# Two-layer graph transformer over 128 graphs of 64 nodes

A Trainium2 kernel in raw Bass, and a series of changes to it. Each change is traced through the code, then its result is given.

The tokens are processed in 32 groups of 256, each group two tiles of 128 partitions, and layer 0 hands its result to layer 1 through `x2` in DRAM. Each engine runs its own queue of `step` calls, a software pipeline in which, in layer 0, attention for group g runs beside the feed-forward part of group `f` = g-1 and the late normalisation of group `e` = g-2. The tensor engine writes eight PSUM banks, the scalar and vector engines move results to SBUF as high and low parts, and the pool adds rows and takes inverse roots. Most hand-overs use a counted semaphore: `then_inc` on the producer and `wait_ge` at a count, usually worked out from the group and tile number.

## The inputs

The reference program's inputs, by name, type and shape:

~~~text
x: float32 [128, 64, 384]
adj: float32 [128, 64, 64]
L0_gnn_wq: float32 [384, 384]
L0_gnn_bq: float32 [384]
L0_gnn_wk: float32 [384, 384]
L0_gnn_bk: float32 [384]
L0_gnn_wv: float32 [384, 384]
L0_gnn_bv: float32 [384]
L0_gnn_wo: float32 [384, 384]
L0_gnn_bo: float32 [384]
L0_gnn_w1: float32 [384, 1536]
L0_gnn_b1: float32 [1536]
L0_gnn_w2: float32 [1536, 384]
L0_gnn_b2: float32 [384]
L0_gnn_alpha1: float32 [384]
L0_gnn_gamma1: float32 [384]
L0_gnn_alpha2: float32 [384]
L0_gnn_gamma2: float32 [384]
L1_gnn_Wq: float32 [384, 384]
L1_gnn_Wk: float32 [384, 384]
L1_gnn_Wv: float32 [384, 384]
L1_gnn_bv: float32 [384]
L1_gnn_Wo: float32 [384, 384]
L1_gnn_bo: float32 [384]
~~~

## The kernel

This version passes the check below. Parts that the changes do not touch are left out, as marked.

~~~python
from contextlib import ExitStack
import concourse.bass as bass
from concourse import mybir
F32 = mybir.dt.float32
F32R = mybir.dt.float32r
ALU = mybir.AluOpType
ACT = mybir.ActivationFunctionType
AX_X = mybir.AxisListType.X
P = 128
GRAPHS, NODES, D = 128, 64, 384
TOKENS = GRAPHS * NODES
TILES = 2
GROUP = TILES * P
GB = GROUP // NODES
NG = TOKENS // GROUP
KT = D // P
H0, H1 = 8, 12
DH0, DH1 = D // H0, D // H1
F = 1536
FC = F // P
FP = FC // 2
RING = 3
EPS_RMS, EPS_LN = 1e-6, 1e-5
ROOT = float(D) ** -0.5
# ... lines 25 to 36 left out
def wait(eng, sem, value):
    if not isinstance(value, int) or value > 0:
        eng.wait_ge(sem, value)
def layer0(nc, x, xT, adj, w, w_next, x2, shared):
    VW = DH0 + 1
    VE = H0 // 2 * VW
    with ExitStack() as ctx:
        def sb(name, shape, dt=F32):
            return ctx.enter_context(nc.sbuf_tensor(name, shape, dt))
        def sem(name):
            return ctx.enter_context(nc.semaphore(name))
        bank = [ctx.enter_context(nc.psum_tensor(f"a_bank{i}", [P, 512], F32)) for i in range(8)]
        A, B, ACC = bank[0:3], bank[3:6], bank[6:8]
        wide = {"wq": D, "wk": D, "wv": 2 * VE, "wo": D, "w1": F, "w2": D}
        tall = {n: FC if n == "w2" else KT for n in wide}
        W = {n: [sb(f"a_{n}_{s}", [P, tall[n], wide[n]], F32R) for s in ("hi", "lo")] for n in ("w1", "w2")}
# ... lines 53 to 71 left out
        STAGE_AT = sum(n for name, n in sizes[:[name for name, _ in sizes].index("q")])
# ... lines 73 to 113 left out
        SLOT = KT * 2 * shared["VE1"]
# ... lines 115 to 125 left out
        def stage(piece):
            return work[:, STAGE_AT + piece[6] * SLOT:STAGE_AT + piece[6] * SLOT + KT * piece[5]]
# ... lines 128 to 146 left out
        SECOND = (range(0, 8), range(8, 16), range(16, len(second)))
        N_CONST = 7 + len(rows) + 4
# ... lines 149 to 236 left out
        def _(pe):
# ... lines 238 to 241 left out
            def qk(g):
                wait(pe, xt_lo, g + 1)
                for u in range(3):
                    if isinstance(g, int) and g == 0:
                        pe.wait_ge(w_lo, 1 if u == 0 else 2)
                    if isinstance(g, int) and g == 1:
                        pe.wait_ge(*((q_done, u + 1) if u < 2 else (k_done, 1)))
                    elif not isinstance(g, int) or g > 1:
                        pe.wait_ge(silu_done, FP * (g - 1) - 2 + u)
# ... lines 251 to 257 left out
                    r.then_inc(qk_mm, 1)
            def values(g, t, ffn):
                if isinstance(g, int) and g == 0:
                    pe.wait_ge(w_lo, 3)
                if t == 0:
                    wait(pe, ctxt_lo, TILES * g)
                elif ffn:
                    pe.wait_ge(x1t_lo, TILES * (g - 1) + 1)
                out = B[2 if t == 0 else 0]
                for k in range(KT):
                    r = mm3(out[:, 0:2 * VE], [xt[j][:, k, t * P:(t + 1) * P] for j in range(2)],
                            [W["wv"][j][:, k, :] for j in range(2)], k == 0, k == KT - 1)
                r.then_inc(v_mm, 1)
            def scores(g, t, ffn):
                if t == 0:
                    pe.wait_ge(q_done, 2 * (g + 1))
                    pe.wait_ge(k_done, g + 1)
                    if ffn:
                        pe.wait_ge(x1t_lo, TILES * g)
                else:
                    pe.wait_ge(v_done, TILES * g + 1)
                out = B[1 + t]
                for k in range(KT):
                    b0, b1_, h = SPAN0[k]
                    for s in range(2):
                        n = TILES * t + s
                        r = pe.matmul(out[64 * s:64 * s + 64, h * NODES:(h + b1_ - b0) * NODES],
                                      q[:, k, n * NODES:(n + 1) * NODES],
                                      k_blocks[:, n, b0:b1_, :].rearrange("p b n -> p (b n)"),
                                      start=k == 0, stop=k == KT - 1, skip_group_check=True)
                r.then_inc(s_mm, 1)
            def turn_p(g, t):
                if t == 1:
                    pe.wait_ge(biased, TILES * (g + 1))
                if isinstance(g, int) and g == 0:
                    pe.wait_ge(const_loaded, 16 * N_CONST)
                pe.wait_ge(exp_done, TILES * g + t + 1)
                if t == 0:
                    pe.wait_ge(v_done, TILES * g + 2)
                for h in range(H0 // 2):
                    r = pe.transpose(B[2 * t][:, h * P:(h + 1) * P], prob[:, t, h * P:(h + 1) * P], ident[:])
                r.then_inc(pt_mm, 1)
            def pv(g, t):
                pe.wait_ge(pt_done, TILES * g + t + 1)
                if t == 1:
                    pe.wait_ge(pt_done, TILES * g + 1)
                pe.wait_ge(v_swapped[t], 32 * (g + 1))
                pe.wait_ge(v_kept, TILES * g + t + 1)
                if t == 0:
                    pe.wait_ge(biased, TILES * g + 1)
                out = B[1 - t]
                for h in range(H0 // 2):
                    for s in range(2):
                        n = TILES * t + s
                        vv = v_pairs[:, n, :].rearrange("p (r h c) -> p h r c", r=2, h=H0 // 2)[:, h]
                        r = pe.matmul(out[64 * s:64 * s + 64, h * 2 * VW:(h + 1) * 2 * VW].rearrange("p (r c) -> p r c", r=2),
                                      pt[:, t, h * P + 64 * s:h * P + 64 * s + 64], vv, start=True, stop=True,
                                      skip_group_check=True)
                r.then_inc(pv_mm, 1)
            def turn_ctx(g, t):
                pe.wait_ge(ctx_done, TILES * g + t + 1)
                if t == 1:
                    pe.wait_ge(pt_done, TILES * g + 2)
                for k in range(KT):
                    r = pe.transpose(B[1 + t][:, k * P:(k + 1) * P], ctxt[:, t, k * P:(k + 1) * P], ident[:])
                r.then_inc(ct_mm, 1)
# ... lines 324 to 333 left out
            def turn_x1(f, t):
# ... lines 335 to 337 left out
                r.then_inc(x1t_mm, 1)
            def ffn1(f, p, att):
                if isinstance(f, int) and f == 0 and p == 0:
                    pe.wait_ge(second_lo, len(second))
                if p == 0:
                    pe.wait_ge(x1t_lo, TILES * (f + 1))
                if p < 3 and att:
                    pe.wait_ge(*((q_done, 2 * (f + 1) + p + 1) if p < 2 else (k_done, f + 2)))
                else:
                    pe.wait_ge(silu_done, FP * f + p - 2)
                for s in range(2):
                    m = 2 * p + s
                    for k in range(KT):
                        r = mm3(A[p % 3][:, s * GROUP:(s + 1) * GROUP],
                                [W["w1"][j][:, k, m * P:(m + 1) * P] for j in range(2)],
                                [x1_t[j][:, k, :] for j in range(2)], k == 0, k == KT - 1)
                r.then_inc(f1_mm, 1)
            def ffn2(f, p):
                pe.wait_ge(hid_lo, FP * f + p + 1)
                if p == 0:
                    wait(pe, y2_done, TILES * f)
                for s in range(2):
                    for t in range(TILES):
                        c = s * GROUP + t * P
                        r = mm3(ACC[t][:, 0:D], [hid[j][:, p % RING, c:c + P] for j in range(2)],
                                [W["w2"][j][:, 2 * p + s, :] for j in range(2)],
                                p == 0 and s == 0, p == FP - 1 and s == 1)
                r.then_inc(f2_mm, 1)
            def step(g, att=True, ffn=True, more=True):
# ... lines 367 to 376 left out
                    ffn1(f, 0, att)
                    ffn1(f, 1, att)
                if att:
                    for t in range(TILES):
                        scores(g, t, ffn)
                if ffn:
                    ffn2(f, 0)
                    ffn1(f, 2, att)
                    ffn2(f, 1)
                    ffn1(f, 3, att)
                if att:
                    for t in range(TILES):
                        turn_p(g, t)
                if ffn:
                    ffn2(f, 2)
                if att:
                    for t in range(TILES):
                        pv(g, t)
                if ffn:
                    ffn1(f, 4, att)
                    ffn2(f, 3)
                if att:
                    for t in range(TILES):
                        turn_ctx(g, t)
# ... lines 401 to 415 left out
        def _(act):
# ... lines 417 to 426 left out
            def take_q(g):
                wait(act, s_mm, TILES * g)
                act.wait_ge(qk_mm, 3 * g + 1)
                for m in range(2):
                    r = act.activation(q[:, m, :], A[0][:, m * GROUP:(m + 1) * GROUP], ACT.Identity, bias=bq[:, m:m + 1])
                r.then_inc(q_done, 1)
                act.wait_ge(qk_mm, 3 * g + 2)
                act.activation(q[:, 2, :], A[1][:, 0:GROUP], ACT.Identity, bias=bq[:, 2:3])
                for b in range(*SPAN0[0][:2]):
                    r = act.activation(k_blocks[:, :, b, :], A[1][:, GROUP:2 * GROUP].rearrange("p (g n) -> p g n", g=GB),
                                       ACT.Identity, bias=kbias[:, b:b + 1], scale=mask[:, b:b + 1])
                r.then_inc(q_done, 1)
            def keep_v(g, t):
                a, b = TILES * t, TILES * t + 1
                act.wait_ge(v_done, TILES * g + t + 1)
                act.activation(v_pairs[0:64, a, 0:VE], v_nat[0:64, t, 0:VE], ACT.Copy)
                act.activation(v_pairs[64:P, b, VE:2 * VE], v_nat[64:P, t, VE:2 * VE], ACT.Copy).then_inc(v_kept, 1)
            def x1t_high(f, t):
                act.wait_ge(x1t_mm, TILES * f + t + 1)
                wait(act, f1_mm, FP * f)
                act.activation(x1_t[0][:, :, t * P:(t + 1) * P], B[t][:, 0:D].rearrange("p (k n) -> p k n", k=KT),
                               ACT.Copy).then_inc(x1t_hi, 1)
            def hidden(f, p):
                act.wait_ge(f1_mm, FP * f + p + 1)
                wait(act, hid_lo, FP * f + p - 1)
                for s in range(2):
                    m = 2 * p + s
                    r = act.activation(silu[:, p % 2, s * GROUP:(s + 1) * GROUP], A[p % 3][:, s * GROUP:(s + 1) * GROUP],
                                       ACT.Silu, bias=b1[:, m:m + 1])
                r.then_inc(silu_done, 1)
                act.wait_ge(silu_done, FP * f + p + 1)
                wait(act, f2_mm, FP * f + p + 1 - RING)
                act.activation(hid[0][:, p % RING, :], silu[:, p % 2, :], ACT.Copy).then_inc(hid_hi, 1)
            def exp(g, t):
                act.wait_ge(shifted, TILES * g + t + 1)
                act.activation(prob[:, t, :], prob[:, t, :], ACT.Exp).then_inc(exp_done, 1)
            def take_pt(g, t):
                act.wait_ge(pt_mm, TILES * g + t + 1)
                wait(act, pv_mm, TILES * (g - 1) + t + 1)
                act.activation(pt[:, t, :], B[2 * t][:, :], ACT.Copy).then_inc(pt_done, 1)
            def ctxt_high(g, t):
                act.wait_ge(ct_mm, TILES * g + t + 1)
                wait(act, o_mm, TILES * (g - 1) + t + 1)
                act.activation(ctx_t[0][:, t, :], B[1 + t][:, 0:D], ACT.Copy).then_inc(ctxt_hi, 1)
            def square(src, done, out, result, n, t, junk, bias=0.0):
                act.wait_ge(done, n)
                act.activation(junk, src[:, t, :], ACT.Square, bias=bias, scale=ROOT, accum_out=out[:, t:t + 1]).then_inc(result, 1)
            high(first[0], first_loaded[0], w_hi)
            split_x(0)
# ... lines 476 to 480 left out
            def step(g, att=True, ffn=True, late=True, more=True):
                f, e = g - 1, g - 2
                fresh = att and not ffn
                if att:
                    take_q(g)
                if ffn:
                    for t in range(TILES):
                        x1t_high(f, t)
                if late:
                    for t in range(TILES):
                        square(z, mean_done, ssq3, sq3_done, 2 * (e + 1), t, ctxt[:, t, :], bias=nmean_c[:, t:t + 1])
                if ffn:
                    hidden(f, 0)
                if att:
                    for t in range(TILES):
                        keep_v(g, t)
                if ffn:
                    hidden(f, 1)
                if fresh:
                    for i in SECOND[0]:
                        second_high(i)
                if att:
                    for t in range(TILES):
                        exp(g, t)
                if ffn:
                    hidden(f, 2)
                if att:
                    for t in range(TILES):
                        take_pt(g, t)
                if ffn:
                    hidden(f, 3)
                    hidden(f, 4)
                if att and more:
# ... lines 514 to 542 left out
        def _(dve):
# ... lines 544 to 572 left out
            def take_v(g, t):
                dve.wait_ge(v_mm, TILES * g + t + 1)
                wait(dve, v_swapped[t], 32 * g)
                wait(dve, v_kept, TILES * (g - 1) + t + 1)
                wait(dve, pv_mm, TILES * (g - 1) + t + 1)
                dve.tensor_tensor(v_nat[:, t, :], B[2 if t == 0 else 0][:, 0:2 * VE],
                                  bv[:].rearrange("p r h c -> p (r h c)"), ALU.add).then_inc(v_done, 1)
            def hidden_low(f, p):
                dve.wait_ge(hid_hi, FP * f + p + 1)
                dve.tensor_tensor(hid[1][:, p % RING, :], silu[:, p % 2, :], hid[0][:, p % RING, :].bitcast(F32),
                                  ALU.subtract).then_inc(hid_lo, 1)
            def soften(g, t):
                s = prob[:, t, :].rearrange("p (h n) -> p h n", h=H0)
                dve.wait_ge(s_mm, TILES * g + t + 1)
                if t == 0:
                    dve.wait_ge(adj_loaded, 16 * (g + 1))
                wait(dve, pt_mm, TILES * (g - 1) + t + 1)
                dve.scalar_tensor_tensor(out=s, in0=B[1 + t][:, :].rearrange("p (h n) -> p h n", h=H0), scalar=SCALE0,
                                         in1=adj_in[:, t, :].unsqueeze(1).broadcast_to([P, H0, NODES]),
                                         op0=ALU.mult, op1=ALU.add).then_inc(biased, 1)
                dve.wait_ge(biased, TILES * g + t + 1)
                dve.tensor_reduce(smax[:, t, :], s, AX_X, ALU.max).then_inc(maxed, 1)
                dve.wait_ge(maxed, TILES * g + t + 1)
                dve.tensor_tensor(s, s, smax[:, t, :].unsqueeze(2).broadcast_to([P, H0, NODES]),
                                  ALU.subtract).then_inc(shifted, 1)
            def take_ctx(g, t):
                o = B[1 - t][:, 0:2 * VE].rearrange("p (h c) -> p h c", c=VW)
                dve.wait_ge(pv_mm, TILES * g + t + 1)
                dve.reciprocal(rden[:, t, :], o[:, :, DH0]).then_inc(rden_done, 1)
                dve.wait_ge(rden_done, TILES * g + t + 1)
                wait(dve, ct_mm, TILES * (g - 1) + t + 1)
                dve.tensor_tensor(ctxt[:, t, :].rearrange("p (h c) -> p h c", h=H0), o[:, :, 0:DH0],
                                  rden[:, t, :].unsqueeze(2).broadcast_to([P, H0, DH0]), ALU.mult).then_inc(ctx_done, 1)
            def ctxt_low(g, t):
                dve.wait_ge(ctxt_hi, TILES * g + t + 1)
                dve.tensor_tensor(ctx_t[1][:, t, :], B[1 + t][:, 0:D], ctx_t[0][:, t, :].bitcast(F32),
                                  ALU.subtract).then_inc(ctxt_lo, 1)
# ... lines 610 to 620 left out
            def take_y2(f, t):
# ... lines 622 to 625 left out
                dve.tensor_tensor(z[:, t, :], ACC[t][:, 0:D], x1_b2[:, t, :], ALU.add).then_inc(y2_done, 1)
            def rms_norm(e):
                dve.wait_ge(rstd2_done, e + 1)
                for t in range(TILES):
                    dve.scalar_tensor_tensor(out=z[:, t, :], in0=z[:, t, :], scalar=rstd2[:, t:t + 1],
                                             in1=rows["alpha2"][:], op0=ALU.mult, op1=ALU.mult).then_inc(z_scaled, 1)
                dve.wait_ge(xres_done, e + 1)
                for t in range(TILES):
                    dve.wait_ge(z_scaled, TILES * e + t + 1)
                    dve.scalar_tensor_tensor(out=z[:, t, :], in0=z[:, t, :], scalar=1.0, in1=x_res[:, t, :], op0=ALU.mult,
                                             op1=ALU.add, accum_out=zsum[:, t:t + 1]).then_inc(z_done, 1)
                dve.wait_ge(z_done, TILES * (e + 1))
                dve.tensor_scalar(nmean[:], zsum[:], -1.0 / D, None, ALU.mult).then_inc(mean_done, 1)
                dve.tensor_scalar(nmean_c[:], zsum[:], -ROOT / D, None, ALU.mult).then_inc(mean_done, 1)
            def layer_norm(e):
                dve.wait_ge(rstd3_done, e + 1)
                for t in range(TILES):
                    dve.tensor_scalar(z[:, t, :], z[:, t, :], nmean[:, t:t + 1], rstd3[:, t:t + 1],
                                      ALU.add, ALU.mult).then_inc(x2_done, 1)
# ... lines 645 to 655 left out
            def step(g, att=True, ffn=True, late=True, more=True):
# ... lines 657 to 663 left out
                    for t in range(TILES):
                        take_v(g, t)
                elif ffn:
                    dve.wait_ge(o_mm, TILES * NG)
                    dve.memset(stage(third[2]), 0.0).then_inc(third_set, 1)
                if late:
                    layer_norm(e)
                if ffn:
                    hidden_low(f, 0)
                    hidden_low(f, 1)
                if fresh:
                    for i in SECOND[0]:
                        split_second(i)
                if att:
                    for t in range(TILES):
                        soften(g, t)
                if ffn:
                    hidden_low(f, 2)
                if ffn:
                    hidden_low(f, 3)
                if att:
                    for t in range(TILES):
                        take_ctx(g, t)
                if ffn:
                    hidden_low(f, 4)
                if att and more:
                    split_x(g + 1)
                if fresh:
                    for i in SECOND[1]:
# ... lines 693 to 706 left out
                elif ffn:
                    for i in range(4):
                        low(third[i], third_hi, i + 1, third_lo)
                if ffn:
                    for t in range(TILES):
                        take_y2(f, t)
                    rms_norm(f)
            step(0, ffn=False, late=False)
            step(1, late=False)
            with dve.Fori(2, NG - 1) as g:
                step(g)
            step(NG - 1, more=False)
            step(NG, att=False)
            step(NG + 1, att=False, ffn=False)
        @block.gpsimd
        def _(pool):
            pool.memset(half[:], -0.5).then_inc(half_set, 1)
            pool.memset(eps_rms[:], EPS_RMS).then_inc(half_set, 1)
            pool.memset(eps_ln[:], EPS_LN).then_inc(half_set, 1)
            pool.wait_ge(half_set, 3)
            pool.wait_ge(const_loaded, 16 * N_CONST)
            def add_row(tensor, row, t):
                return pool.tensor_tensor(tensor[:, t, :], tensor[:, t, :], rows[row][:], ALU.add)
            def bias_x(g):
                pool.wait_ge(x_loaded, 16 * (g + 1))
                for t in range(TILES):
                    r = add_row(x_bo, "bo", t)
                r.then_inc(xbo_done, 1)
            def bias_res(e):
                pool.wait_ge(res_loaded, 16 * (e + 1))
                for t in range(TILES):
                    r = add_row(x_res, "gamma2", t)
                r.then_inc(xres_done, 1)
            def root(g, mean_sq, ready, ms, ms_done, eps, out, done):
                pool.wait_ge(ready, TILES * (g + 1))
                pool.tensor_tensor(ms[:], mean_sq[:], eps[:], ALU.add).then_inc(ms_done, 1)
                pool.wait_ge(ms_done, g + 1)
                pool.tensor_tensor(out[:], ms[:], half[:], ALU.pow).then_inc(done, 1)
            def step(g, att=True, ffn=True, late=True, more=True):
                f, e = g - 1, g - 2
                if late:
                    root(e, ssq3, sq3_done, ms3, ms3_done, eps_ln, rstd3, rstd3_done)
                if ffn:
                    bias_res(f)
                if att:
                    bias_x(g)
                if att:
                    root(g, ssq1, sq1_done, ms1, ms1_done, eps_rms, rstd1, rstd1_done)
                    for t in range(TILES):
                        pool.wait_ge(x1_scaled, TILES * g + t + 1)
                        add_row(x1, "gamma1", t).then_inc(x1_done, 1)
                if ffn:
                    root(f, ssq2, sq2_done, ms2, ms2_done, eps_rms, rstd2, rstd2_done)
                if att:
                    for t in range(TILES):
                        pool.wait_ge(x1_done, TILES * g + t + 1)
                        wait(pool, y2_done, TILES * (g - 1) + t + 1)
                        pool.tensor_tensor(x1_b2[:, t, :], x1[:, t, :], rows["b2"][:], ALU.add).then_inc(x1b2_done, 1)
            step(0, ffn=False, late=False)
            step(1, late=False)
# ... lines 767 to 771 left out
def layer1(nc, x2, adj, out, shared):
    VW = DH1 + 1
    VE = H1 // 2 * VW
    S = H1 * NODES
    with ExitStack() as ctx:
        def sb(name, shape, dt=F32):
            return ctx.enter_context(nc.sbuf_tensor(name, shape, dt))
        def sem(name):
            return ctx.enter_context(nc.semaphore(name))
        one = [ctx.enter_context(nc.psum_tensor(f"b_bank{i}", [P, 512], F32)) for i in range(4)]
        two = [ctx.enter_context(nc.psum_tensor(f"b_banks{i}", [P, 1024], F32)) for i in range(2)]
        W = {n: shared["W"][n.lower()] for n in ("Wq", "Wk", "Wv", "Wo")}
# ... lines 784 to 786 left out
        x_in, res, y = sb("b_x", [P, TILES, D]), sb("b_res", [P, TILES, D]), sb("b_y", [P, TILES, D])
        adj_in, bias = sb("b_adj", [P, TILES, NODES]), sb("b_bias", [P, TILES, NODES])
        xt = [sb(f"b_xt_{s}", [P, KT, GROUP], F32R) for s in ("hi", "lo")]
        q = sb("b_q", [P, KT, GROUP])
        k_blocks = sb("b_k_blocks", [P, GB, NB1, NODES])
        v_nat, v_pairs = sb("b_v_nat", [P, TILES, 2 * VE]), sb("b_v_pairs", [P, GB, 2 * VE])
        prob, pt = sb("b_p", [P, TILES, S]), sb("b_pt", [P, TILES, S])
        ctxt = sb("b_ctx", [P, TILES, D])
        ctx_t = [sb(f"b_ctxt_{s}", [P, TILES, D], F32R) for s in ("hi", "lo")]
        smax, samax, rden = (sb(f"b_{n}", [P, TILES, H1]) for n in ("smax", "samax", "rden"))
        ysum, nmean, nmean_c, ssq = (sb(f"b_{n}", [P, TILES]) for n in ("ysum", "nmean", "nmean_c", "ssq"))
        var, rstd = sb("b_var", [P, TILES]), sb("b_rstd", [P, TILES])
        pairs_zeroed = sem("b_pairs_zeroed")
# ... lines 800 to 814 left out
        def _(sp):
# ... lines 816 to 833 left out
            load_adj(0)
            def step(g, front=True, back=True, late=True, more=True):
                if front and more:
                    load_x(g + 1)
                if late:
                    store(g - 2)
                if back:
                    load_res(g - 1)
                if front:
                    for t in range(TILES):
                        swap_v(g, t)
                    if more:
                        load_adj(g + 1)
# ... lines 847 to 855 left out
        def _(pe):
            def mm3(out, lhs, rhs, first, last):
                for n, (a, b) in enumerate(((0, 0), (1, 0), (0, 1))):
                    r = pe.matmul(out, lhs[a], rhs[b], start=first and n == 0, stop=last and n == 2)
                return r
            def turn_x(g, t):
                pe.wait_ge(x_loaded, 16 * (g + 1))
                wait(pe, k_done, g)
                for k in range(KT):
                    r = pe.transpose(one[1 + t][:, k * P:(k + 1) * P], x_in[:, t, k * P:(k + 1) * P], ident[:])
                r.then_inc(xt_mm, 1)
            def qk(g):
                pe.wait_ge(xt_lo, TILES * (g + 1))
                wait(pe, ctxt_lo, TILES * (g - 1))
                for u in range(3):
# ... lines 871 to 877 left out
                    r.then_inc(qk_mm, 1)
            def values(g, t):
                if t == 0:
                    wait(pe, y_done, TILES * (g - 1))
                else:
                    pe.wait_ge(q_done, 2 * g + 1)
                out = one[3 if t == 0 else 0]
                for k in range(KT):
                    r = mm3(out[:, 0:2 * VE], [xt[j][:, k, t * P:(t + 1) * P] for j in range(2)],
                            [W["Wv"][j][:, k, :] for j in range(2)], k == 0, k == KT - 1)
                r.then_inc(v_mm, 1)
            def scores(g, t, back):
                pe.wait_ge(q_done, 2 * (g + 1))
                pe.wait_ge(k_done, g + 1)
                if back:
                    pe.wait_ge(pt_done, TILES * (g - 1) + t + 1)
                for k in range(KT):
                    b0, b1_, h = SPAN1[k]
                    for s in range(2):
                        n = TILES * t + s
                        r = pe.matmul(two[t][64 * s:64 * s + 64, h * NODES:(h + b1_ - b0) * NODES],
                                      q[:, k, n * NODES:(n + 1) * NODES],
                                      k_blocks[:, n, b0:b1_, :].rearrange("p b n -> p (b n)"),
                                      start=True, stop=True, skip_group_check=True)
                r.then_inc(s_mm, 1)
            def turn_p(g, t):
                pe.wait_ge(exp_done, TILES * g + t + 1)
                if t == 0:
                    wait(pe, y_done, TILES * g)
                for h in range(H1 // 2):
                    r = pe.transpose(two[t][:, h * P:(h + 1) * P], prob[:, t, h * P:(h + 1) * P], ident[:])
                r.then_inc(pt_mm, 1)
            def pv(g, t, front):
                pe.wait_ge(pt_done, TILES * g + t + 1)
                pe.wait_ge(v_swapped[t], 32 * (g + 1))
                pe.wait_ge(v_kept, TILES * g + t + 1)
                if front:
                    pe.wait_ge(*((q_done, 2 * (g + 2)) if t == 0 else (k_done, g + 2)))
                for s in range(2):
                    for h in range(H1 // 2):
                        n = TILES * t + s
                        vv = v_pairs[:, n, :].rearrange("p (r h c) -> p h r c", r=2, h=H1 // 2)[:, h]
                        r = pe.matmul(one[1 + t][64 * s:64 * s + 64, h * 2 * VW:(h + 1) * 2 * VW].rearrange("p (r c) -> p r c", r=2),
                                      pt[:, t, h * P + 64 * s:h * P + 64 * s + 64], vv, start=True, stop=True,
                                      skip_group_check=True)
                r.then_inc(pv_mm, 1)
            def turn_ctx(g, t, front):
                pe.wait_ge(ctx_done, TILES * g + t + 1)
                if front:
                    pe.wait_ge(v_done, TILES * (g + 1) + t + 1)
                for k in range(KT):
                    r = pe.transpose(one[3 if t == 0 else 0][:, k * P:(k + 1) * P], ctxt[:, t, k * P:(k + 1) * P], ident[:])
                r.then_inc(ct_mm, 1)
            def attn_out(g, t, front):
                pe.wait_ge(ctxt_lo, TILES * g + t + 1)
                if t == 1 and front:
                    pe.wait_ge(biased, TILES * (g + 1) + 1)
                o = one[3] if t == 0 else two[0]
                for k in range(KT):
# ... lines 937 to 941 left out
            def step(g, front=True, back=True, more=True):
                b = g - 1
                if front:
                    qk(g)
                if back:
                    for t in range(TILES):
                        turn_p(b, t)
                for t in range(TILES):
                    if front:
                        values(g, t)
                    if back:
                        pv(b, t, front)
                for t in range(TILES):
                    if back:
                        turn_ctx(b, t, front)
                    if front:
                        scores(g, t, back)
                if front and more:
                    for t in range(TILES):
                        if back:
                            pe.wait_ge(ctx_done, TILES * b + t + 1)
                        turn_x(g + 1, t)
                if back:
                    for t in range(TILES):
                        attn_out(b, t, front)
            step(0, back=False)
            step(1)
            with pe.Fori(2, NG - 1) as g:
                step(g)
# ... lines 971 to 973 left out
        def _(act):
# ... lines 975 to 980 left out
            def take_q(g):
                wait(act, s_mm, TILES * g)
                act.wait_ge(qk_mm, 3 * g + 1)
                act.activation(q[:, 0:2, :].rearrange("p k n -> p (k n)"), one[0][:], ACT.Copy).then_inc(q_done, 1)
                act.wait_ge(qk_mm, 3 * g + 2)
                act.activation(q[:, 2, :], one[1][:, 0:GROUP], ACT.Copy)
                for b in range(*SPAN1[0][:2]):
                    r = act.activation(k_blocks[:, :, b, :], one[1][:, GROUP:2 * GROUP].rearrange("p (g n) -> p g n", g=GB),
                                       ACT.Copy, scale=mask[:, b:b + 1])
                r.then_inc(q_done, 1)
            def keep_v(g, t):
                a, b = TILES * t, TILES * t + 1
                act.wait_ge(v_done, TILES * g + t + 1)
                act.activation(v_pairs[0:64, a, 0:VE], v_nat[0:64, t, 0:VE], ACT.Copy)
                act.activation(v_pairs[64:P, b, VE:2 * VE], v_nat[64:P, t, VE:2 * VE], ACT.Copy).then_inc(v_kept, 1)
            def exp(g, t):
                act.wait_ge(shifted, TILES * g + t + 1)
                act.activation(prob[:, t, :], prob[:, t, :], ACT.Exp).then_inc(exp_done, 1)
            def take_pt(g, t):
                act.wait_ge(pt_mm, TILES * g + t + 1)
                wait(act, pv_mm, TILES * (g - 1) + t + 1)
                act.activation(pt[:, t, :], two[t][:, 0:S], ACT.Copy).then_inc(pt_done, 1)
            def ctxt_high(g, t):
                act.wait_ge(ct_mm, TILES * g + t + 1)
                wait(act, o_mm, TILES * (g - 1) + t + 1)
                act.activation(ctx_t[0][:, t, :], one[3 if t == 0 else 0][:, 0:D], ACT.Copy).then_inc(ctxt_hi, 1)
            def square(g, t):
                act.wait_ge(mean_done, 2 * (g + 1))
                act.activation(ctxt[:, t, :], y[:, t, :], ACT.Square, bias=nmean_c[:, t:t + 1], scale=ROOT,
                               accum_out=ssq[:, t:t + 1]).then_inc(sq_done, 1)
            for t in range(TILES):
                xt_high(0, t)
            def step(g, front=True, back=True, more=True):
                b = g - 1
                if back:
                    exp(b, 1)
                if front:
                    take_q(g)
                if back:
                    for t in range(TILES):
                        take_pt(b, t)
                if front:
                    for t in range(TILES):
                        keep_v(g, t)
                if back:
                    for t in range(TILES):
                        ctxt_high(b, t)
                if front and more:
                    for t in range(TILES):
                        xt_high(g + 1, t)
                if front:
                    exp(g, 0)
                if back:
                    for t in range(TILES):
                        square(b, t)
            step(0, back=False)
            step(1)
            with act.Fori(2, NG - 1) as g:
# ... lines 1039 to 1042 left out
        def _(dve):
            dve.memset(v_pairs[:], 0.0).then_inc(pairs_zeroed, 1)
            def xt_low(g, t):
                dve.wait_ge(xt_hi, TILES * g + t + 1)
                hi, lo = (xt[j][:, :, t * P:(t + 1) * P] for j in range(2))
                dve.tensor_tensor(lo, one[1 + t][:, 0:D].rearrange("p (k n) -> p k n", k=KT), hi.bitcast(F32),
                                  ALU.subtract).then_inc(xt_lo, 1)
            def take_k(g):
# ... lines 1051 to 1057 left out
                r.then_inc(k_done, 1)
            def take_v(g, t):
                dve.wait_ge(v_mm, TILES * g + t + 1)
                wait(dve, v_swapped[t], 32 * g)
                wait(dve, v_kept, TILES * (g - 1) + t + 1)
                wait(dve, pv_mm, TILES * (g - 1) + t + 1)
                dve.tensor_tensor(v_nat[:, t, :], one[3 if t == 0 else 0][:, 0:2 * VE],
                                  bv[:].rearrange("p r h c -> p (r h c)"), ALU.add).then_inc(v_done, 1)
            def soften(g, t):
                s = prob[:, t, :].rearrange("p (h n) -> p h n", h=H1)
                dve.wait_ge(s_mm, TILES * g + t + 1)
                if t == 0:
                    dve.wait_ge(bias_done, g + 1)
                wait(dve, pt_mm, TILES * (g - 1) + t + 1)
                dve.scalar_tensor_tensor(out=s, in0=two[t][:, 0:S].rearrange("p (h n) -> p h n", h=H1), scalar=SCALE1,
                                         in1=bias[:, t, :].unsqueeze(1).broadcast_to([P, H1, NODES]),
                                         op0=ALU.mult, op1=ALU.add).then_inc(biased, 1)
                dve.wait_ge(biased, TILES * g + t + 1)
                dve.tensor_reduce(smax[:, t, :], s, AX_X, ALU.max).then_inc(maxed, 1)
                wait(dve, rden_masked, TILES * (g - 1) + t + 1)
                dve.tensor_reduce(samax[:, t, :], s, AX_X, ALU.max, apply_absolute_value=True).then_inc(magnitude, 1)
            def take_ctx(g, t):
                o = one[1 + t][:, 0:2 * VE].rearrange("p (h c) -> p h c", c=VW)
                dve.wait_ge(pv_mm, TILES * g + t + 1)
                dve.reciprocal(rden[:, t, :], o[:, :, DH1]).then_inc(rden_done, 1)
                dve.wait_ge(rden_done, TILES * g + t + 1)
                dve.wait_ge(magnitude, TILES * g + t + 1)
                dve.scalar_tensor_tensor(out=rden[:, t, :], in0=samax[:, t, :], scalar=0.0, in1=rden[:, t, :],
                                         op0=ALU.is_gt, op1=ALU.mult).then_inc(rden_masked, 1)
                dve.wait_ge(rden_masked, TILES * g + t + 1)
                wait(dve, ct_mm, TILES * (g - 1) + t + 1)
                dve.tensor_tensor(ctxt[:, t, :].rearrange("p (h c) -> p h c", h=H1), o[:, :, 0:DH1],
                                  rden[:, t, :].unsqueeze(2).broadcast_to([P, H1, DH1]), ALU.mult).then_inc(ctx_done, 1)
            def ctxt_low(g, t):
                dve.wait_ge(ctxt_hi, TILES * g + t + 1)
                dve.tensor_tensor(ctx_t[1][:, t, :], one[3 if t == 0 else 0][:, 0:D], ctx_t[0][:, t, :].bitcast(F32),
                                  ALU.subtract).then_inc(ctxt_lo, 1)
            def finish(g):
# ... lines 1096 to 1102 left out
                dve.wait_ge(y_done, TILES * (g + 1))
                dve.tensor_scalar(nmean[:], ysum[:], -1.0 / D, None, ALU.mult).then_inc(mean_done, 1)
                dve.tensor_scalar(nmean_c[:], ysum[:], -ROOT / D, None, ALU.mult).then_inc(mean_done, 1)
            def norm(g):
                dve.wait_ge(rstd_done, g + 1)
# ... lines 1108 to 1112 left out
            def step(g, front=True, back=True, late=True, more=True):
                b = g - 1
                if front:
                    take_k(g)
                if late:
                    norm(g - 2)
                for t in range(TILES):
                    if front:
                        take_v(g, t)
                    if back:
                        take_ctx(b, t)
                if back:
                    ctxt_low(b, 0)
                if front:
                    soften(g, 0)
                if back:
                    ctxt_low(b, 1)
                if front and more:
                    for t in range(TILES):
                        xt_low(g + 1, t)
                if front:
                    soften(g, 1)
                if back:
                    finish(b)
            step(0, back=False, late=False)
            step(1, late=False)
            with dve.Fori(2, NG - 1) as g:
                step(g)
# ... lines 1141 to 1144 left out
        def _(pool):
            pool.memset(half[:], -0.5).then_inc(half_set, 1)
            pool.memset(eps_ln[:], EPS_LN).then_inc(half_set, 1)
            pool.wait_ge(half_set, 2)
            def double_adj(g):
                pool.wait_ge(adj_loaded, 16 * (g + 1))
                wait(pool, biased, TILES * g)
                pool.tensor_tensor(bias[:], adj_in[:], adj_in[:], ALU.add).then_inc(bias_done, 1)
            def bias_res(g):
                pool.wait_ge(res_loaded, 16 * (g + 1))
                for t in range(TILES):
                    r = pool.tensor_tensor(res[:, t, :], res[:, t, :], bo[:], ALU.add)
                r.then_inc(res_done, 1)
            def shift(g, t):
                s = prob[:, t, :].rearrange("p (h n) -> p h n", h=H1)
                pool.wait_ge(maxed, TILES * g + t + 1)
                pool.wait_ge(magnitude, TILES * g + t + 1)
                pool.tensor_tensor(s, s, smax[:, t, :].unsqueeze(2).broadcast_to([P, H1, NODES]),
                                   ALU.subtract).then_inc(shifted, 1)
            def root(g):
                pool.wait_ge(sq_done, TILES * (g + 1))
                pool.tensor_tensor(var[:], ssq[:], eps_ln[:], ALU.add).then_inc(var_done, 1)
                pool.wait_ge(var_done, g + 1)
                pool.tensor_tensor(rstd[:], var[:], half[:], ALU.pow).then_inc(rstd_done, 1)
            def step(g, front=True, back=True, more=True):
                if front:
                    double_adj(g)
                if back:
                    bias_res(g - 1)
                if front:
                    for t in range(TILES):
                        shift(g, t)
                if back:
                    root(g - 1)
# ... lines 1179 to 1184 left out
def program(nc, a, out):
    x2 = nc.dram_tensor("x2", (TOKENS, D), F32).ap()
# ... lines 1187 to 1195 left out
    with ExitStack() as ctx:
        def sb(name, shape, dt=F32):
            return ctx.enter_context(nc.sbuf_tensor(name, shape, dt))
# ... lines 1199 to 1204 left out
def kernel(**inputs):
# ... lines 1206 to 1229 left out
    for name, value in host.items():
        arrays[f"in_{name}"] = value
        args[name] = nc.dram_tensor(f"in_{name}", value.shape, F32, kind="ExternalInput").ap()
    out = nc.dram_tensor("out", (TOKENS, D), F32, kind="ExternalOutput").ap()
# ... lines 1234 to 1237 left out
~~~

## The check

Each version is built for the chip and then run in the instruction-level simulator with its race detector on. The run must end, and the outputs must be finite and agree with the reference within bounds. A version can fail by a data race (a PSUM bank conflict among them), a semaphore race, a deadlock, NaN or inf, wrong values, a read of memory that it has not written, or a refusal by the build. The simulator fills memory that was never written with NaN and refuses most reads of bytes that still belong to an earlier tile.

## Change 1, to the kernel above

~~~diff
--- before.py
+++ after.py
@@ -287,8 +287,6 @@
                                       start=k == 0, stop=k == KT - 1, skip_group_check=True)
                 r.then_inc(s_mm, 1)
             def turn_p(g, t):
-                if t == 1:
-                    pe.wait_ge(biased, TILES * (g + 1))
                 if isinstance(g, int) and g == 0:
                     pe.wait_ge(const_loaded, 16 * N_CONST)
                 pe.wait_ge(exp_done, TILES * g + t + 1)
@@ -299,8 +297,6 @@
                 r.then_inc(pt_mm, 1)
             def pv(g, t):
                 pe.wait_ge(pt_done, TILES * g + t + 1)
-                if t == 1:
-                    pe.wait_ge(pt_done, TILES * g + 1)
                 pe.wait_ge(v_swapped[t], 32 * (g + 1))
                 pe.wait_ge(v_kept, TILES * g + t + 1)
                 if t == 0:
@@ -860,6 +856,7 @@
                 return r
             def turn_x(g, t):
                 pe.wait_ge(x_loaded, 16 * (g + 1))
+                wait(pe, q_done, 2 * g)
                 wait(pe, k_done, g)
                 for k in range(KT):
                     r = pe.transpose(one[1 + t][:, k * P:(k + 1) * P], x_in[:, t, k * P:(k + 1) * P], ident[:])
@@ -946,21 +943,25 @@
                 if back:
                     for t in range(TILES):
                         turn_p(b, t)
-                for t in range(TILES):
-                    if front:
-                        values(g, t)
-                    if back:
+                if front:
+                    values(g, 0)
+                if back:
+                    for t in range(TILES):
                         pv(b, t, front)
-                for t in range(TILES):
-                    if back:
-                        turn_ctx(b, t, front)
-                    if front:
-                        scores(g, t, back)
+                if front:
+                    values(g, 1)
+                if back:
+                    turn_ctx(b, 0, front)
                 if front and more:
                     for t in range(TILES):
                         if back:
                             pe.wait_ge(ctx_done, TILES * b + t + 1)
                         turn_x(g + 1, t)
+                if back:
+                    turn_ctx(b, 1, front)
+                if front:
+                    for t in range(TILES):
+                        scores(g, t, back)
                 if back:
                     for t in range(TILES):
                         attn_out(b, t, front)
@@ -1012,8 +1013,6 @@
                 xt_high(0, t)
             def step(g, front=True, back=True, more=True):
                 b = g - 1
-                if back:
-                    exp(b, 1)
                 if front:
                     take_q(g)
                 if back:
@@ -1023,13 +1022,15 @@
                     for t in range(TILES):
                         keep_v(g, t)
                 if back:
-                    for t in range(TILES):
-                        ctxt_high(b, t)
+                    ctxt_high(b, 0)
                 if front and more:
                     for t in range(TILES):
                         xt_high(g + 1, t)
-                if front:
-                    exp(g, 0)
+                if back:
+                    ctxt_high(b, 1)
+                if front:
+                    for t in range(TILES):
+                        exp(g, t)
                 if back:
                     for t in range(TILES):
                         square(b, t)
@@ -1116,22 +1117,23 @@
                     take_k(g)
                 if late:
                     norm(g - 2)
-                for t in range(TILES):
-                    if front:
-                        take_v(g, t)
-                    if back:
+                if front:
+                    take_v(g, 0)
+                if back:
+                    for t in range(TILES):
                         take_ctx(b, t)
+                if front:
+                    take_v(g, 1)
                 if back:
                     ctxt_low(b, 0)
-                if front:
-                    soften(g, 0)
+                if front and more:
+                    for t in range(TILES):
+                        xt_low(g + 1, t)
                 if back:
                     ctxt_low(b, 1)
-                if front and more:
-                    for t in range(TILES):
-                        xt_low(g + 1, t)
-                if front:
-                    soften(g, 1)
+                if front:
+                    for t in range(TILES):
+                        soften(g, t)
                 if back:
                     finish(b)
             step(0, back=False, late=False)
~~~

The change drops a `biased` wait from layer 0's `turn_p` and a `pt_done` wait from its `pv`, and reorders layer 1's tensor, scalar and vector queues, adding a `q_done` wait to `turn_x`. Two things are to be checked: whether the remaining waits keep `B[0]` and `B[2]` from being overwritten before they are read, and whether `turn_x` writes `one[1]` and `one[2]` only after their readers finish.

`scores(g, 1)` fills `B[2]`, `soften(g, 1)` reads it, and `turn_p(g, 1)` overwrites it. `turn_p(g, 1)` still waits for `exp_done` at 2g+2; `exp(g, 1)` waits for `shifted` at 2g+2, and `soften` raises that only after `dve.wait_ge(biased, TILES * g + t + 1)`. The read is over. `B[0]` passes from `turn_p(g, 0)` through `take_pt(g, 0)` to `pv(g, 1)`, which waits for `pt_done` at 2g+2. Each `take_pt` adds one, so that count includes tile 0.

`turn_x(g + 1, t)` writes `one[1 + t]`. `take_q(g)` reads `one[1]` and ends at `q_done` 2(g+1), exactly what `wait(pe, q_done, 2 * g)` asks with argument g+1. This covers `step(0, back=False)`, where `scores` now stands behind `turn_x` and no `pv` waits. `k_done` is awaited at g+1.

With `back`, `take_ctx(b, t)` is the reader, and its last instruction raises `ctx_done` to 2b+t+1, awaited before each `turn_x`. `take_q(g)` needs `qk(g)` and the previous group's scores, and `take_ctx` needs `values(g, 0)` and `pv`, all queued ahead of `turn_x`.

Verdict: it passes the check.

Result: the version passed the check.

## Change 2, on top of change 1

~~~diff
--- before.py
+++ after.py
@@ -706,7 +706,6 @@
                 if ffn:
                     for t in range(TILES):
                         take_y2(f, t)
-                    rms_norm(f)
             step(0, ffn=False, late=False)
             step(1, late=False)
             with dve.Fori(2, NG - 1) as g:
@@ -741,11 +740,12 @@
             def step(g, att=True, ffn=True, late=True, more=True):
                 f, e = g - 1, g - 2
                 if late:
+                    root(e, ssq2, sq2_done, ms2, ms2_done, eps_rms, rstd2, rstd2_done)
+                    bias_res(e)
+                if att:
+                    bias_x(g)
+                if late:
                     root(e, ssq3, sq3_done, ms3, ms3_done, eps_ln, rstd3, rstd3_done)
-                if ffn:
-                    bias_res(f)
-                if att:
-                    bias_x(g)
                 if att:
                     root(g, ssq1, sq1_done, ms1, ms1_done, eps_rms, rstd1, rstd1_done)
                     for t in range(TILES):
~~~

Layer 0's vector `step` loses its closing `rms_norm(f)` call, and the pool's `step` runs the `ssq2` `root` and `bias_res` for group `e` under `late`. Two things are to be checked: whether the pool's new order gives `rstd2_done` and `xres_done` to their waiters in time, and whether `mean_done` reaches the count that `square` awaits for `ssq3` in every group.

The pool's new `root(e, ssq2, ...)` stands under `late`, and the older `root(f, ssq2, ...)` under `ffn` is left in place. Group 0 passes through the older call in `step(1)`, where the `ALU.pow` instruction reads `ms2`, and through the new one at g = 2. That call asks `sq2_done` for 2, already reached, and its add writes `ms2`. Between them the pool waits on `x1_done`, raised by adds queued ahead of the `pow`, and on `y2_done`, raised by `take_y2`. Neither follows the `pow`, so the write to `ms2` races with its read. On a chip this overlap alone would do no harm: the Trainium skill page "GPSIMD Engine Reference" says each core finishes its share of one instruction before starting the next, and `ms2` keeps its partitions.

In layer 0's printed lines `mean_done` is raised only in `rms_norm`, whose one call is removed while `late` still calls `layer_norm(e)`. It stays at 0, and `square` awaits 2 for group 0, so the scalar queue would stop for good. The pool's write needs nothing from that `square`, so the race is met first.

Verdict: it fails with a data race.

Result: the version failed with a data race.

~~~text
RaceCondition: Single-core race (core 0)
WRITE(a_ms2) without proper synchronization with prior op READ(a_ms2) which is Pool instruction #24, but this WRITE is only synchronized with Pool instructions through #23.
Prior Instruction I-2717 :  PL TensorTensor wait:S[ms2_done]>=1 out=[dt.float32@a_rstd2_set:[[2, 128], [1, 2]]] in=[dt.float32@a_ms2_set:[[2, 128], [1, 2]], dt.float32@a_half_set:[[2, 128], [1, 2]]] op=AluOpType.pow  update:S[rstd2_done]++1
Current Instruction I-2734 :  PL TensorTensor wait:S[sq2_done]>=R[Pool_tmp_2731] out=[dt.float32@a_ms2_set:[[2, 128], [1, 2]]] in=[dt.float32@a_ssq2_set:[[2, 128], [1, 2]], dt.float32@a_eps_rms_set:[[2, 128], [1, 2]]] op=AluOpType.add  update:S[ms2_done]++1
~~~

## Change 3, on top of change 1

~~~diff
--- before.py
+++ after.py
@@ -376,18 +376,20 @@
                     for t in range(TILES):
                         scores(g, t, ffn)
                 if ffn:
+                    ffn1(f, 2, att)
                     ffn2(f, 0)
-                    ffn1(f, 2, att)
                     ffn2(f, 1)
+                if att:
+                    turn_p(g, 0)
+                if ffn:
                     ffn1(f, 3, att)
                 if att:
-                    for t in range(TILES):
-                        turn_p(g, t)
+                    pv(g, 0)
+                    turn_p(g, 1)
                 if ffn:
                     ffn2(f, 2)
                 if att:
-                    for t in range(TILES):
-                        pv(g, t)
+                    pv(g, 1)
                 if ffn:
                     ffn1(f, 4, att)
                     ffn2(f, 3)
@@ -786,7 +788,7 @@
         q = sb("b_q", [P, KT, GROUP])
         k_blocks = sb("b_k_blocks", [P, GB, NB1, NODES])
         v_nat, v_pairs = sb("b_v_nat", [P, TILES, 2 * VE]), sb("b_v_pairs", [P, GB, 2 * VE])
-        prob, pt = sb("b_p", [P, TILES, S]), sb("b_pt", [P, TILES, S])
+        score, prob, pt = (sb(f"b_{n}", [P, TILES, S]) for n in ("score", "p", "pt"))
         ctxt = sb("b_ctx", [P, TILES, D])
         ctx_t = [sb(f"b_ctxt_{s}", [P, TILES, D], F32R) for s in ("hi", "lo")]
         smax, samax, rden = (sb(f"b_{n}", [P, TILES, H1]) for n in ("smax", "samax", "rden"))
@@ -1065,11 +1067,11 @@
                 dve.tensor_tensor(v_nat[:, t, :], one[3 if t == 0 else 0][:, 0:2 * VE],
                                   bv[:].rearrange("p r h c -> p (r h c)"), ALU.add).then_inc(v_done, 1)
             def soften(g, t):
-                s = prob[:, t, :].rearrange("p (h n) -> p h n", h=H1)
+                s = score[:, t, :].rearrange("p (h n) -> p h n", h=H1)
                 dve.wait_ge(s_mm, TILES * g + t + 1)
                 if t == 0:
                     dve.wait_ge(bias_done, g + 1)
-                wait(dve, pt_mm, TILES * (g - 1) + t + 1)
+                wait(dve, shifted, TILES * (g - 1) + t + 1)
                 dve.scalar_tensor_tensor(out=s, in0=two[t][:, 0:S].rearrange("p (h n) -> p h n", h=H1), scalar=SCALE1,
                                          in1=bias[:, t, :].unsqueeze(1).broadcast_to([P, H1, NODES]),
                                          op0=ALU.mult, op1=ALU.add).then_inc(biased, 1)
@@ -1158,10 +1160,10 @@
                     r = pool.tensor_tensor(res[:, t, :], res[:, t, :], bo[:], ALU.add)
                 r.then_inc(res_done, 1)
             def shift(g, t):
-                s = prob[:, t, :].rearrange("p (h n) -> p h n", h=H1)
+                s, p = (b[:, t, :].rearrange("p (h n) -> p h n", h=H1) for b in (score, prob))
                 pool.wait_ge(maxed, TILES * g + t + 1)
-                pool.wait_ge(magnitude, TILES * g + t + 1)
-                pool.tensor_tensor(s, s, smax[:, t, :].unsqueeze(2).broadcast_to([P, H1, NODES]),
+                wait(pool, pt_mm, TILES * (g - 1) + t + 1)
+                pool.tensor_tensor(p, s, smax[:, t, :].unsqueeze(2).broadcast_to([P, H1, NODES]),
                                    ALU.subtract).then_inc(shifted, 1)
             def root(g):
                 pool.wait_ge(sq_done, TILES * (g + 1))
~~~

Layer 0's tensor queue interleaves `turn_p` and `pv` with the feed-forward matmuls, and layer 1 gets a `score` buffer that `soften` writes and `shift` reads into `prob`. Two things are to be checked: whether the tensor order meets the unchanged scalar and vector orders without a circular wait, and whether both `shift` and the `samax` reduction finish reading `score` before the next `soften` writes it.

On the vector queue `hidden_low(f, 3)` stands ahead of both `take_ctx` calls. It needs `hidden(f, 3)`, which the scalar queue runs after `take_pt(g, 1)`; that needs `turn_p(g, 1)`, placed after `pv(g, 0)`. `pv(g, 0)` needs `take_pt(g, 0)`, earlier on the scalar queue, and nothing from `take_ctx`. `hidden(f, 3)` also needs `ffn1(f, 3)` and `ffn2(f, 0)`, both queued before `pv(g, 0)`. `pv(g, 1)` follows `ffn2(f, 2)`, whose `hid_lo` comes from `hidden_low(f, 2)`. `hidden(f, 2)`, ahead of `take_pt`, needs `ffn1(f, 2)`, ahead of `turn_p(g, 0)`. No circle closes.

In layer 1, `shift(g - 1, t)` reads `score[:, t, :]` and `smax`, then raises `shifted` to 2(g-1)+t+1, the count `soften(g, t)` now awaits before writing. The `samax` reduction raises `magnitude`; `take_ctx(b, t)`, with `b` = g-1, executes `dve.wait_ge(magnitude, TILES * g + t + 1)` ahead of `soften(g, t)` on the vector queue. Both readers have finished. `shift` no longer writes what `samax` reads, and it fills `prob` only after `pt_mm` shows that `turn_p(g - 1, t)` has read it.

Verdict: it passes the check.

Result: the version passed the check.
